# A change to a kernel

A Trainium2 kernel in raw Bass. Each change is traced through the code before it is run; then its result is given, and at the end why.

## The inputs

From the reference program:

~~~python
kernel_name = 'mk_conv_preact_d2_conv_nchw256_r2_5adcac'
_drawn_inputs = setup_inputs
def setup_inputs(seed: int=0):
    np.random.seed(seed)
    _w = jnp.asarray
    def _rec_inputs():
        import jax
        import jax.numpy as jnp
        _gk = jax.random.key(seed)
        x = -0.0003929 + 0.9999 * jax.random.normal(jax.random.fold_in(_gk, 1), (16, 128, 32, 32), jnp.float32)
        return x
    x = _rec_inputs()
    def _L0_conv_setup():
        import jax, jax.numpy as jnp
        import numpy as np
        from jax import lax
        BN_EPS = 1e-05
        key = jax.random.key(seed)
        ks = jax.random.split(key, 4)
        B, C1, H, W = (16, 128, 32, 32)
        E, C2, K = (4, 128, 3)
        x = jax.random.normal(ks[0], (B, C1, H, W), dtype=jnp.float32)
        w_route = jax.random.normal(ks[1], (E, C1), dtype=jnp.float32) * 0.02
        b_route = jnp.zeros((E,), dtype=jnp.float32)
        w_experts = jax.random.normal(ks[2], (E, C2, C1, K, K), dtype=jnp.float32) * 0.02
        bn_gamma = jnp.ones((C2,), dtype=jnp.float32)
        bn_beta = jnp.zeros((C2,), dtype=jnp.float32)
        bn_mean = jnp.zeros((C2,), dtype=jnp.float32)
        bn_var = jnp.ones((C2,), dtype=jnp.float32)
        return {'x': x, 'w_route': w_route, 'b_route': b_route, 'w_experts': w_experts, 'bn_gamma': bn_gamma, 'bn_beta': bn_beta, 'bn_mean': bn_mean, 'bn_var': bn_var}
    _L0_conv_all = _L0_conv_setup()
    _L0_conv_in = {k: v for k, v in _L0_conv_all.items() if k in ('w_route', 'b_route', 'w_experts', 'bn_gamma', 'bn_beta', 'bn_mean', 'bn_var')}
    del _L0_conv_all
    def _L1_conv_setup():
        import jax, jax.numpy as jnp
        import numpy as np
        key = jax.random.key(seed)
        kx, kw = jax.random.split(key)
        x = jax.random.normal(kx, (32, 128, 56, 56), dtype=jnp.float32)
        W = jax.random.normal(kw, (128, 128, 3, 3), dtype=jnp.float32)
        return {'x': x, 'W': W}
    _L1_conv_all = _L1_conv_setup()
    _L1_conv_in = {k: v for k, v in _L1_conv_all.items() if k in ('W',)}
    del _L1_conv_all
    return {'x': x, 'L0_conv_w_route': _L0_conv_in['w_route'], 'L0_conv_b_route': _L0_conv_in['b_route'], 'L0_conv_w_experts': _L0_conv_in['w_experts'], 'L0_conv_bn_gamma': _L0_conv_in['bn_gamma'], 'L0_conv_bn_beta': _L0_conv_in['bn_beta'], 'L0_conv_bn_mean': _L0_conv_in['bn_mean'], 'L0_conv_bn_var': _L0_conv_in['bn_var'], 'L1_conv_W': _L1_conv_in['W']}
def setup_inputs(seed=0):
    import zlib
    import numpy as np
    out = dict(_drawn_inputs(seed))
    spreads = {'L0_conv_b_route': (0.0, 0.381),
     'L0_conv_bn_gamma': (1.0, 0.2),
     'L0_conv_bn_beta': (0.0, 0.1),
     'L0_conv_bn_mean': (0.0, 0.1),
     'L0_conv_bn_var': (1.0, 0.2)}
    factors = {'L0_conv_w_route': 52.774}
    for name, (base, spread) in spreads.items():
        noise = np.random.default_rng([zlib.crc32(name.encode()), seed]).standard_normal(out[name].shape)
        drawn = base * np.exp(spread * noise) if base else spread * noise
        out[name] = jnp.asarray(drawn.astype(out[name].dtype))
    for name, factor in factors.items():
        out[name] = (out[name] * factor).astype(out[name].dtype)
    return out
~~~

## The kernel

This version passes the check below. Parts that the changes do not touch are left out, as marked.

~~~python
from contextlib import ExitStack
import numpy as np
import concourse.bass as bass
from concourse import mybir
F32 = mybir.dt.float32
F16 = mybir.dt.float16
I32 = mybir.dt.int32
ALU = mybir.AluOpType
ACT = mybir.ActivationFunctionType
B, C, H, W = 16, 128, 32, 32
E, K = 4, 3
HW = H * W
GSIZE = 4
PH = H + 2
KCO = K * C
BANK = 512
GN_EPS = 1e-5
BN_EPS = 1e-5
ACT_SCALE = 256.0
ROOT_HW = 32.0
TILES, TROWS = H // 4, 4
POINTS = 6
M1, M2, P1, P2, P0, PINF = range(POINTS)
INVERSE_SCALE = -1.0 / 6.0
# ... lines 25 to 42 stand in the diff
            return ctx.enter_context(nc.sbuf_tensor(name, shape, dt))
        def psum(name, shape):
            return ctx.enter_context(nc.psum_tensor(name, shape, F32))
        def sem(name):
# ... lines 47 to 56 stand in the diff
        minus = sb("minus", [C, BANK])
        sums = sb("sums", [C, TILES, 2, W])
        diffs = sb("diffs", [C, TILES, 2, W])
# ... lines 60 to 65 left out
        ws_raw = sb("ws_raw", [C, K * KCO])
        ws = sb("ws", [C, K * KCO], F16)
        prm = sb("prm", [C, P_COLS])
# ... lines 69 to 77 stand in the diff
        bn_mscale = sb("bn_mscale", [C, 1])
        bn_shift = sb("bn_shift", [C, 1])
        bn_direct = sb("bn_direct", [C, 1])
# ... lines 81 to 93 stand in the diff
        ysum = sb("ysum", [C, B])
        zr = sb("zr", [C, B])
        pooled = sb("pooled", [C, B, E])
        th = sb("th", [C, B, E])
        route = sb("route", [C, B, E])
        pb = psum("pb", [C, TILES, 2, W])
        pa = psum("pa", [C, TILES, 2, W])
        pe_ = psum("pe_", [C, TILES, 2, W])
# ... lines 102 to 109 stand in the diff
        zeroed = sem("zeroed")
        gdist_ready = sem("gdist_ready")
        gge_ready = sem("gge_ready")
        gmat_ready = sem("gmat_ready")
        bn_ve_ready = sem("bn_ve_ready")
        bn_rs_ready = sem("bn_rs_ready")
# ... lines 116 to 133 stand in the diff
        th_ready = sem("th_ready")
        route_ready = sem("route_ready")
        xn_ready = sem("xn_ready")
        mix_first = sem("mix_first")
        mixed = sem("mixed")
# ... lines 139 to 142 left out
        v_ready = sem("v_ready")
        direct_ready = sem("direct_ready")
        m_ready = sem("m_ready")
# ... lines 146 to 161 left out
        ND = 1
# ... lines 163 to 168 stand in the diff
            return ap.rearrange("p t k w -> p (t k w)")
        def wait(eng, s, n):
            if n > 0:
                eng.wait_ge(s, n)
# ... lines 173 to 181 stand in the diff
            return (IN if c < LAG else MID), (2 if c < B else 1)
        def small_bank(c):
            return pc[:, c - 1, :] if c in (1, 2) else ps[:]
        def gnm(c, a, b):
            return small_bank(c)[:, 2 * c + a:2 * c + b]
        def gvar(c, a, b):
            return small_bank(c)[:, 64 + 2 * c + a:64 + 2 * c + b]
# ... lines 189 to 194 left out
        def wait_h(eng, i):
            if i == B - 1:
                eng.wait_ge(h_ready, h_before(i) + 2)
            elif i in DVE_RESIDUAL:
                eng.wait_ge(h_ready, h_before(i) + 1)
            else:
# ... lines 201 to 207 stand in the diff
                return ((BANK, BANK + BANK // 2), (0, BANK), (BANK + BANK // 2, HW))
            return ((0, BANK), (BANK, HW))
# ... lines 210 to 218 left out
        def _(sp):
            def load(i):
# ... lines 221 to 228 stand in the diff
            load_row(G0, 0)
            load_row(G2, 2)
            load(2)
            load(3)
            sp.dma_start(ws_raw[:], ws_v).then_inc(ws_loaded, 16)
            for i in range(4, B):
                sp.wait_ge(x_loaded[i - 3], 16)
# ... lines 236 to 249 left out
        def _(pool):
            g = nc.gpsimd
            def power(c):
                a, b = cols(c)
                pool.wait_ge(ve_ready, c + 1)
                g.tensor_tensor(rstd[:, c, a:b], ve[:, c, a:b], nhalf[:, a:b], ALU.pow).then_inc(rstd_ready, 1)
            def residual(i):
                pool.wait_ge(silu_ready, silus(i))
                g.dma_start(img(i), flat3(y[i % 2][:]), accum_op=ALU.add).then_inc(added[i % 2], 16)
            def add_output(i):
                pool.wait_ge(h_stored[i], 16)
                pool.wait_ge(evacuated, i + 1)
# ... lines 262 to 270 stand in the diff
            g.tensor_tensor(bn_rs[:], bn_ve[:], nhalf[:, 0:1], ALU.pow).then_inc(bn_rs_ready, 1)
            for c in range(LAG):
# ... lines 273 to 283 left out
        def _(pe):
# ... lines 285 to 288 left out
            def group_means(c):
                a, b = cols(c)
                if b > IN:
                    pe.wait_ge(nm_in_ready, c + 1)
# ... lines 293 to 328 stand in the diff
                    c0, c1 = reach(kx, 0, W, W)
                    mm = mm_(bank[:, :, j, c0:c1], weights[:, kx * C:(kx + 1) * C],
                             V[t % 2][:, :, k, c0 + kx - 1:c1 + kx - 1], start=(n == 0), stop=(n == K - 1))
                return mm
# ... lines 333 to 340 left out
            def plus_points(t):
# ... lines 342 to 344 left out
                for j, k in enumerate((P1, P2)):
                    pe.wait_ge(kernel_ready, 4 * r + k + 1)
                    mm = point(t, pa, j, k, UM[t % 2][:, k, :])
                mm.then_inc(m_ready, 1)
            def end_points(t):
                r = rank(t)
# ... lines 351 to 357 stand in the diff
                r0, r1 = reach(ky, first // W, last // W, H)
                c0, c1 = reach(kx, 0, W, W)
                rows = conv_psum(first, last).rearrange("p (h w) -> p h w", w=W)
                mm = mm_(rows[:, r0 - first // W:r1 - first // W, c0:c1], ws[:, tap * C:(tap + 1) * C],
# ... lines 362 to 372 left out
            def sign_conv_last():
                i = B - 1
                one, two, three = out_parts(i)
                for part, (first, last) in ((0, two), (0, one), (1, one), (1, two), (0, three), (1, three)):
# ... lines 377 to 384 left out
                    if part == 0 and (first, last) == three:
                        pe.wait_ge(sums_ready, 2 * (B - ND))
                    for tap in TAP_ORDER:
                        product(i, part, tap, first, last)
            pe.wait_ge(zeroed, 2)
            warm(WARM[0])
# ... lines 391 to 423 stand in the diff
                    sign_conv_last()
# ... lines 425 to 437 stand in the diff
            activation = nc.scalar.activation
            def mean_in(i):
                act.wait_ge(x_loaded[i], 16)
                wait(act, nm_in_ready, i)
                activation(junk["mean"][:], img(i), ACT.Identity, scale=-1.0 / (HW * ROOT_HW),
                           accum_out=nm[:, i, IN:IN + 1]).then_inc(nm_in_ready, 1)
            def var_in(i):
                act.wait_ge(nm_in_ready, i + 1)
                wait(act, var_in_ready, i)
                activation(junk["var"][:], img(i), ACT.Square, bias=nm[:, i, IN:IN + 1], scale=1.0 / ROOT_HW,
                           accum_out=var[:, i, IN:IN + 1]).then_inc(var_in_ready, 1)
# ... lines 449 to 453 left out
            def var_mid(i):
                c = i + LAG
                wait_h(act, i)
                act.wait_ge(nm_mid_ready, i + 1)
                wait(act, var_mid_ready, i)
                activation(junk["mid"][:], img(i), ACT.Square, bias=nm[:, c, MID:MID + 1], scale=1.0 / ROOT_HW,
                           accum_out=var[:, c, MID:MID + 1]).then_inc(var_mid_ready, 1)
# ... lines 461 to 478 stand in the diff
                act.wait_ge(logits_ready, i + 1)
                activation(th[:, i, :], logits(i), ACT.Tanh, scale=0.5).then_inc(th_ready, 1)
                act.wait_ge(th_ready, i + 1)
# ... lines 482 to 499 stand in the diff
            def copy_minus(t):
                r = rank(t)
                act.wait_ge(m_ready, 3 * r + 1)
                wait(act, sums_ready, 2 * r)
                activation(minus[:], flat3(pb[:]), ACT.Copy).then_inc(minus_ready, 1)
            def silu(i):
# ... lines 506 to 511 left out
                elif i < B - 1:
                    act.wait_ge(y_ready, 4 * (rank(i) + 1))
                    activation(flat3(y[i % 2][:]), flat3(y[i % 2][:]), ACT.Silu, bias=bn_shift[:, 0:1],
                               scale=bn_tiles[:, 0:1], accum_out=ysum[:, i:i + 1]).then_inc(silu_ready, 1)
                else:
                    for half in range(2):
                        act.wait_ge(y_ready, 4 * rank(i) + 4 + 2 * half)
                        part = flat3(y[i % 2][:, half * (TILES // 2):(half + 1) * (TILES // 2), :, :])
                        activation(part, part, ACT.Silu, bias=bn_shift[:, 0:1], scale=bn_tiles[:, 0:1]) \
# ... lines 521 to 527 stand in the diff
                    activation(hi[i % 2][:, first:last, :], img(i).rearrange("p (h w) -> p h w", h=H)[:, first:last, :],
                               ACT.Identity, bias=nbias[:, c, MID:MID + 1], scale=rstd[:, c, MID:MID + 1]) \
                        .then_inc(hi_ready, 1)
            def split_hn(i):
                c = i + LAG
                wait(act, lo_ready, i)
                activation(hn[:], img(i), ACT.Identity, bias=nbias[:, c, MID:MID + 1],
                           scale=rstd[:, c, MID:MID + 1]).then_inc(hn_ready, 1)
            def evacuate(i):
                act.wait_ge(conv_ready, 2 * (i + 1))
# ... lines 538 to 596 stand in the diff
        def _(dve):
# ... lines 598 to 616 stand in the diff
                v.tensor_tensor(bn_full[:], bn_rs[:], prm[:, P_GAMMA:P_GAMMA + 1], ALU.mult).then_inc(bn_ready, 1)
                dve.wait_ge(bn_ready, 1)
                v.tensor_tensor(bn_mscale[:], bn_full[:], prm[:, P_MEAN:P_MEAN + 1], ALU.mult).then_inc(bn_ready, 1)
                v.tensor_scalar(bn_direct[:], bn_full[:], 1.0 / ACT_SCALE, None, ALU.mult).then_inc(bn_ready, 1)
                v.tensor_scalar(bn_tiles[:], bn_full[:], INVERSE_SCALE / ACT_SCALE, None, ALU.mult) \
                 .then_inc(bn_ready, 1)
# ... lines 623 to 665 stand in the diff
                if e == 1:
# ... lines 667 to 678 stand in the diff
                                       op0=ALU.mult, op1=ALU.add).then_inc(even_ready, 1)
# ... lines 680 to 686 stand in the diff
                 .then_inc(kernel_ready, 1)
                dve.wait_ge(even_ready, 2 * r + 2)
                v.scalar_tensor_tensor(out=um[:, first + 1, :], in0=u[:, G1, :], scalar=2.0 * sign,
                                       in1=even[:, 1, :], op0=ALU.mult, op1=ALU.add).then_inc(kernel_ready, 1)
# ... lines 691 to 700 stand in the diff
            def transform(i):
                if i < ND or i >= B:
# ... lines 703 to 717 left out
            def inverse_sums(t):
                r = rank(t)
                dve.wait_ge(minus_ready, r + 1)
                dve.wait_ge(m_ready, 3 * r + 2)
                v.tensor_tensor(flat3(sums[:]), flat3(pa[:]), minus[:], ALU.add).then_inc(sums_ready, 1)
                v.tensor_tensor(flat3(diffs[:]), flat3(pa[:]), minus[:], ALU.subtract).then_inc(sums_ready, 1)
# ... lines 724 to 739 left out
            def inverse_outer(t):
                r, yt = rank(t), y[t % 2]
                dve.wait_ge(outer_ready, 2 * r + 2)
                dve.wait_ge(m_ready, 3 * r + 3)
                for a, b in ((0, TILES // 2), (TILES // 2, TILES)) if t == B - 1 else ((0, TILES),):
                    for k, row, scale in ((0, 0, K_ZERO), (1, 3, K_INF)):
                        v.scalar_tensor_tensor(out=yt[:, a:b, row, :], in0=pe_[:, a:b, k, :], scalar=scale,
                                               in1=outer[:, a:b, k, :], op0=ALU.mult, op1=ALU.add) \
                         .then_inc(y_ready, 1)
            def residual(i):
                dve.wait_ge(silu_ready, silus(i))
                v.tensor_tensor(img(i), flat3(y[i % 2][:]), img(i), ALU.add).then_inc(h_ready, 1)
            def residual_last():
                i = B - 1
                for half in range(2):
                    dve.wait_ge(silu_ready, i + 1 + half)
                    part = img(i)[:, half * BANK:(half + 1) * BANK]
                    rows = flat3(y[i % 2][:, half * (TILES // 2):(half + 1) * (TILES // 2), :, :])
# ... lines 758 to 764 stand in the diff
                dve.wait_ge(hi_ready, i + 1 + (i == B - 1))
                if i >= 2:
                    dve.wait_ge(conv_ready, 2 * (i - 1))
                v.tensor_tensor(flat(lo[i % 2][:]), hn[:], flat(hi[i % 2][:]), ALU.subtract).then_inc(lo_ready, 1)
            def output_part(i, n):
                first, last = out_parts(i)[n]
                dve.wait_ge(conv_ready, 2 * i + 1 + n)
                part = img(i)[:, first:last]
# ... lines 773 to 856 stand in the diff
    from concourse.bass_utils import run_bass_kernel_spmd
# ... lines 858 to 872 left out
~~~

## The check

Each version is built for the chip and then run in the instruction-level simulator with its race detector on. The run must end, and the outputs must be finite and agree with the reference within bounds. A version can fail by a data race, a semaphore race, a deadlock, NaN or inf, wrong values, a read of memory that it has not written, or a refusal by the build. The simulator fills memory that was never written with NaN and refuses most reads of bytes that still belong to an earlier tile.

## Change 1, to the kernel above

~~~diff
--- before.py
+++ after.py
@@ -25,18 +25,21 @@
 K_ZERO, K_INF = -1.5, -6.0
 G0, G2, G1 = 0, 1, 2
 KX_ORDER = (1, 0, 2)
+DIRECT_PARTS = ((G1, (1,)), (G1, (0, 2)), (G0, (0, 1, 2)), (G2, (0, 1, 2)))
 TAP_ORDER = (4, 3, 5, 1, 0, 2, 7, 6, 8)
 MID, IN = 0, 1
 LAG = 3
 CHAINS = B + LAG
 LATE = 2
-WARM = (9, 4)
+RING = 3
+QUARTERS = 4
+WARM = (7, 3)
 P_GAMMA, P_BETA, P_MEAN, P_VAR, P_WROUTE, P_BROUTE, P_COLS = 0, 1, 2, 3, 4, 8, 12
 def build(nc, x, w_experts, w_sign, params, out):
     x_v = x.rearrange("b c h w -> b c (h w)")
     out_v = out.rearrange("b c h w -> b c (h w)")
     we_v = w_experts.rearrange("p k e x o -> p k e (x o)")
-    x_halves = x.rearrange("b c (s h) w -> b s c (h w)", s=2)
+    x_quarters = x.rearrange("b c (s h) w -> b s c (h w)", s=QUARTERS)
     ws_v = w_sign.rearrange("p y x o -> p (y x o)")
     with ExitStack() as ctx:
         def sb(name, shape, dt=F32):
@@ -47,10 +50,10 @@
             return ctx.enter_context(nc.semaphore(name))
         X = sb("X", [C, B * HW])
         we = sb("we", [C, E, K, KCO])
-        U = [sb(f"U{p}", [C, K, KCO]) for p in range(2)]
+        U = [sb(f"U{p}", [C, K, KCO]) for p in range(RING)]
         UM = [sb(f"UM{p}", [C, 4, KCO]) for p in range(2)]
         even = sb("even", [C, 2, KCO])
-        xn = [sb(f"xn{p}", [C, PH, W]) for p in range(2)]
+        xn = [sb(f"xn{p}", [C, PH, W]) for p in range(RING)]
         e_rows = sb("e_rows", [C, TILES, TROWS, W])
         f_rows = sb("f_rows", [C, TILES, 2, W])
         V = [sb(f"V{p}", [C, TILES, POINTS, W]) for p in range(2)]
@@ -69,9 +72,10 @@
         ones = sb("ones", [C, C])
         gdist = sb("gdist", [C, C], I32)
         gge = sb("gge", [C, C])
+        gsum = sb("gsum", [C, C])
         gmat = sb("gmat", [C, C])
-        gmat_hw = sb("gmat_hw", [C, C])
         nhalf = sb("nhalf", [C, 2])
+        epsilon = sb("epsilon", [C, 1])
         bn_ve = sb("bn_ve", [C, 1])
         bn_rs = sb("bn_rs", [C, 1])
         bn_full = sb("bn_full", [C, 1])
@@ -81,13 +85,15 @@
         bn_tiles = sb("bn_tiles", [C, 1])
         bshare = sb("bshare", [C, E])
         wroute = sb("wroute", [C, E])
-        halves = {i: sb(f"halves{i}", [C, 2, 6]) for i in (0, 1, B - 1)}
+        parts = {i: sb(f"parts{i}", [C, n, 6]) for i, n in ((0, QUARTERS), (1, 2), (B - 1, 2))}
         agg = {i: sb(f"agg{i}", [C, 2]) for i in (0, 1, B - 1)}
         junk = {n: sb(f"junk_{n}", [C, HW]) for n in ("mean", "var", "mid")}
         warm_out = sb("warm_out", [C, 1])
         nm = sb("nm", [C, CHAINS, 2])
         var = sb("var", [C, CHAINS, 2])
+        dev = sb("dev", [C, B])
         dev2 = sb("dev2", [C, CHAINS, 2])
+        spread = sb("spread", [C, CHAINS, 2])
         ve = sb("ve", [C, CHAINS, 2])
         rstd = sb("rstd", [C, CHAINS, 2])
         nbias = sb("nbias", [C, CHAINS, 2])
@@ -102,8 +108,8 @@
         pc = psum("pc", [C, 2, BANK])
         pd = psum("pd", [C, 2, BANK])
         ps = psum("ps", [C, BANK])
-        x_half_loaded = sem("x_half_loaded")
-        x_loaded = [sem(f"x_loaded{i}") for i in range(B)]
+        x_quarter_loaded = [sem(f"x_quarter_loaded{q}") for q in range(QUARTERS)]
+        x_loaded = {i: sem(f"x_loaded{i}") for i in range(1, B)}
         we_loaded = [sem(f"we_loaded{g}") for g in range(K)]
         ws_loaded = sem("ws_loaded")
         prm_loaded = sem("prm_loaded")
@@ -116,18 +122,21 @@
         bn_ready = sem("bn_ready")
         route_prm_ready = sem("route_prm_ready")
         ws_ready = sem("ws_ready")
-        halves_ready = sem("halves_ready")
+        parts_ready = sem("parts_ready")
         agg_ready = sem("agg_ready")
         nm_in_ready = sem("nm_in_ready")
         nm_mid_ready = sem("nm_mid_ready")
         var_in_ready = sem("var_in_ready")
         var_mid_ready = sem("var_mid_ready")
         gnm_ready = sem("gnm_ready")
+        dev_ready = sem("dev_ready")
         dev2_ready = sem("dev2_ready")
+        spread_ready = sem("spread_ready")
         gvar_ready = sem("gvar_ready")
         ve_ready = sem("ve_ready")
         rstd_ready = sem("rstd_ready")
-        nbias_ready = sem("nbias_ready")
+        nbias_mid_ready = sem("nbias_mid_ready")
+        nbias_in_ready = sem("nbias_in_ready")
         zr_ready = sem("zr_ready")
         pooled_ready = sem("pooled_ready")
         logits_ready = sem("logits_ready")
@@ -163,6 +172,9 @@
         DVE_RESIDUAL = (0, B - 2, B - 1)
         def img(i):
             return X[:, i * HW:(i + 1) * HW]
+        def quarter(q):
+            n = HW // QUARTERS
+            return img(0)[:, q * n:(q + 1) * n]
         def flat(ap):
             return ap.rearrange("p a b -> p (a b)")
         def flat3(ap):
@@ -173,9 +185,13 @@
         def rank(t):
             return max(t - ND, 0)
         def mixes_before(t):
-            return K * (E - 1) * min(t, ND) + (E - 1) * rank(t)
+            return len(DIRECT_PARTS) * (E - 1) * min(t, ND) + (E - 1) * rank(t)
         def firsts_before(t):
-            return K * min(t, ND) + rank(t)
+            return len(DIRECT_PARTS) * min(t, ND) + rank(t)
+        def kernel_part(u, part):
+            g, taps = DIRECT_PARTS[part]
+            row = u[:, g, :].rearrange("p (k n) -> p k n", k=K)
+            return row[:, taps[0]:taps[-1] + 1:max(taps[-1] - taps[0], 2) if len(taps) == 2 else 1, :]
         def direct_bank(i):
             return (pc, pd)[i + 2 - ND]
         def cols(c):
@@ -201,7 +217,7 @@
                 eng.wait_ge(added[i % 2], 16 * (dma_added_before(i) + 1))
         def silus(i):
             return i + 1 + (i == B - 1)
-        def dev2s(c):
+        def columns_to(c):
             return sum(cols(k)[1] - cols(k)[0] for k in range(c + 1))
         def out_parts(i):
             if i == B - 1:
@@ -221,8 +237,8 @@
                 sp.dma_start(img(i), x_v[i, :, :]).then_inc(x_loaded[i], 16)
             def load_row(slot, row):
                 sp.dma_start(we[:, :, slot, :], we_v[:, row, :, :]).then_inc(we_loaded[slot], 16)
-            sp.dma_start(img(0)[:, 0:BANK], x_halves[0, 0, :, :]).then_inc(x_half_loaded, 16)
-            sp.dma_start(img(0)[:, BANK:HW], x_halves[0, 1, :, :]).then_inc(x_loaded[0], 16)
+            for q in (0, 2):
+                sp.dma_start(quarter(q), x_quarters[0, q, :, :]).then_inc(x_quarter_loaded[q], 16)
             sp.dma_start(prm[:], params).then_inc(prm_loaded, 16)
             load(1)
             load_row(G1, 1)
@@ -262,9 +278,10 @@
                 g.dma_start(out_v[i, :, :], ev[i % 2][:], accum_op=ALU.add).then_inc(out_added[i % 2], 16)
             g.memset(nhalf[:], -0.5).then_inc(zeroed, 1)
             g.memset(ones[:], 1.0).then_inc(zeroed, 1)
+            g.memset(epsilon[:], GN_EPS / ACT_SCALE ** 2).then_inc(zeroed, 1)
             g.iota(gdist[:], [[GSIZE, C // GSIZE], [0, GSIZE]], base=0, channel_multiplier=-1) \
              .then_inc(gdist_ready, 1)
-            for p in range(2):
+            for p in range(RING):
                 g.memset(xn[p][:, 0:PH:PH - 1, :], 0.0).then_inc(zeroed, 1)
             pool.wait_ge(zeroed, 1)
             pool.wait_ge(bn_ve_ready, 1)
@@ -293,36 +310,33 @@
                 if a == MID:
                     pe.wait_ge(nm_mid_ready, c - LAG + 1)
                 if c > 2:
-                    last = 1 if c == 3 else c
-                    pe.wait_ge(nbias_ready, last)
-                    pe.wait_ge(zr_ready, min(last, B))
-                    pe.wait_ge(th_ready, min(last, B))
-                mm_(gnm(c, a, b), gmat[:], nm[:, c, a:b], start=True, stop=True).then_inc(gnm_ready, 1)
+                    wait(pe, nbias_mid_ready, c - LAG)
+                    pe.wait_ge(nbias_in_ready, min(c, B))
+                    pe.wait_ge(dev_ready, min(c, B))
+                    pe.wait_ge(th_ready, min(c, B))
+                mm_(gnm(c, a, b), gsum[:], nm[:, c, a:b], start=True, stop=True).then_inc(gnm_ready, 1)
             def group_vars(c):
                 a, b = cols(c)
-                if b > IN:
-                    pe.wait_ge(var_in_ready, c + 1)
-                if a == MID:
-                    pe.wait_ge(var_mid_ready, c - LAG + 1)
-                pe.wait_ge(dev2_ready, dev2s(c))
-                mm_(gvar(c, a, b), gmat[:], var[:, c, a:b], start=True, stop=False)
-                mm_(gvar(c, a, b), gmat_hw[:], dev2[:, c, a:b], start=False, stop=True).then_inc(gvar_ready, 1)
+                pe.wait_ge(spread_ready, columns_to(c))
+                mm_(gvar(c, a, b), gmat[:], spread[:, c, a:b], start=True, stop=True).then_inc(gvar_ready, 1)
             def route_logits(i):
                 pe.wait_ge(pooled_ready, i + 1)
                 mm_(logits(i), ones[:], pooled[:, i, :], start=True, stop=True).then_inc(logits_ready, 1)
-            def direct_part(i, n, half):
-                slot, ky = ((G1, 1), (G0, 0), (G2, 2))[n]
-                pe.wait_ge(xn_ready, 1 if i == n == half == 0 else i + 2)
-                pe.wait_ge(mixed, mixes_before(i) + (E - 1) * (n + 1))
+            def direct_part(i, part, half):
+                slot, taps = DIRECT_PARTS[part]
+                ky = {G0: 0, G1: 1, G2: 2}[slot]
+                last = part == len(DIRECT_PARTS) - 1
+                pe.wait_ge(xn_ready, 1 if i == part == half == 0 else i + 2)
+                pe.wait_ge(mixed, mixes_before(i) + (E - 1) * (part + 1))
                 r0, r1 = reach(ky, half * (H // 2), (half + 1) * (H // 2), H)
                 rows = direct_bank(i)[:, half, :].rearrange("p (h w) -> p h w", w=W)
-                for kx in KX_ORDER:
+                for kx in taps:
                     c0, c1 = reach(kx, 0, W, W)
                     mm = mm_(rows[:, r0 - half * (H // 2):r1 - half * (H // 2), c0:c1],
-                             U[i % 2][:, slot, kx * C:(kx + 1) * C],
-                             xn[i % 2][:, r0 + ky:r1 + ky, c0 + kx - 1:c1 + kx - 1],
-                             start=(n == 0 and kx == KX_ORDER[0]), stop=(n == K - 1 and kx == KX_ORDER[-1]))
-                if n == K - 1:
+                             U[i % RING][:, slot, kx * C:(kx + 1) * C],
+                             xn[i % RING][:, r0 + ky:r1 + ky, c0 + kx - 1:c1 + kx - 1],
+                             start=(part == 0), stop=(last and kx == taps[-1]))
+                if last:
                     mm.then_inc(direct_ready, 1)
             def point(t, bank, j, k, weights):
                 for n, kx in enumerate(KX_ORDER):
@@ -351,7 +365,7 @@
                 pe.wait_ge(v_ready, 5 * r + 5)
                 wait(pe, y_ready, 4 * r)
                 for j, (k, slot) in enumerate(((P0, G0), (PINF, G2))):
-                    mm = point(t, pe_, j, k, U[t % 2][:, slot, :])
+                    mm = point(t, pe_, j, k, U[t % RING][:, slot, :])
                 mm.then_inc(m_ready, 1)
             def product(i, part, tap, first, last):
                 ky, kx = tap // K, tap % K
@@ -391,33 +405,34 @@
             pe.wait_ge(gmat_ready, 2)
             group_means(0)
             group_vars(0)
+            route_logits(0)
             group_means(1)
             group_vars(1)
-            route_logits(0)
-            route_logits(1)
             warm(WARM[1])
             direct_part(0, 0, 0)
             direct_part(0, 0, 1)
             direct_part(0, 1, 0)
+            route_logits(1)
+            direct_part(0, 1, 1)
+            direct_part(0, 2, 0)
             group_means(2)
-            direct_part(0, 1, 1)
+            direct_part(0, 2, 1)
             group_vars(2)
-            direct_part(0, 2, 0)
+            direct_part(0, 3, 0)
             route_logits(2)
-            direct_part(0, 2, 1)
+            direct_part(0, 3, 1)
             for t in range(1, B + 1):
+                c = t + LAG - 1
                 if t < B:
                     minus_points(t)
                     if t == 1:
-                        group_means(t + LAG - 1)
+                        group_means(c)
                     else:
-                        group_vars(t + LAG - 1)
+                        group_vars(c)
                     plus_points(t)
                     if t == 1:
-                        group_vars(t + LAG - 1)
+                        group_vars(c)
                     end_points(t)
-                    if t + LAG - 1 < B:
-                        route_logits(t + LAG - 1)
                 if t == 1:
                     pe.wait_ge(ws_ready, 1)
                 if t == B:
@@ -425,13 +440,15 @@
                 else:
                     sign_half(t - 1, 0, 0)
                     sign_half(t - 1, 0, 1)
+                    if c < B:
+                        route_logits(c)
                     if t == B - 1:
-                        group_means(t + LAG)
+                        group_means(c + 1)
                     sign_half(t - 1, 1, 0)
                     if t < B - 1:
-                        group_means(t + LAG)
+                        group_means(c + 1)
                     else:
-                        group_vars(t + LAG)
+                        group_vars(c + 1)
                     sign_half(t - 1, 1, 1)
         @block.scalar
         def _(act):
@@ -461,18 +478,44 @@
             def deviations(c):
                 a, b = cols(c)
                 act.wait_ge(gnm_ready, c + 1)
+                if b > IN:
+                    act.wait_ge(nm_in_ready, c + 1)
+                    act.wait_ge(var_in_ready, c + 1)
+                if a == MID:
+                    act.wait_ge(nm_mid_ready, c - LAG + 1)
+                    act.wait_ge(var_mid_ready, c - LAG + 1)
                 for k in range(a, b):
                     activation(dev2[:, c, k:k + 1], gnm(c, k, k + 1), ACT.Square, bias=nm[:, c, k:k + 1],
-                               scale=-1.0).then_inc(dev2_ready, 1)
+                               scale=-1.0 / ROOT_HW).then_inc(dev2_ready, 1)
+                for k in range(a, b):
+                    act.wait_ge(dev2_ready, columns_to(c) - (b - 1 - k))
+                    activation(spread[:, c, k:k + 1], dev2[:, c, k:k + 1], ACT.Identity, bias=var[:, c, k:k + 1],
+                               scale=float(HW)).then_inc(spread_ready, 1)
+            def variance(c):
+                a, b = cols(c)
+                act.wait_ge(gvar_ready, c + 1)
+                activation(ve[:, c, a:b], gvar(c, a, b), ACT.Identity, bias=epsilon[:, 0:1],
+                           scale=1.0 / ACT_SCALE ** 2).then_inc(ve_ready, 1)
+            def bias(c, k):
+                act.wait_ge(rstd_ready, c + 1)
+                activation(nbias[:, c, k:k + 1], gnm(c, k, k + 1), ACT.Copy,
+                           scale=rstd[:, c, k:k + 1]).then_inc((nbias_mid_ready, nbias_in_ready)[k], 1)
+            def deviation_in(i):
+                activation(dev[:, i:i + 1], gnm(i, IN, IN + 1), ACT.Identity, bias=nm[:, i, IN:IN + 1],
+                           scale=-1.0 / ROOT_HW).then_inc(dev_ready, 1)
+            def pooled_plane(i):
+                act.wait_ge(dev_ready, i + 1)
+                activation(zr[:, i:i + 1], dev[:, i:i + 1], ACT.Copy, scale=rstd[:, i, IN:IN + 1]) \
+                    .then_inc(zr_ready, 1)
             def normalise(i):
-                act.wait_ge(nbias_ready, i + 1)
-                if i - 2 >= ND:
-                    act.wait_ge(v_ready, 5 * (rank(i - 2) + 1))
-                elif i - 2 >= 0:
-                    act.wait_ge(direct_ready, 2 * (i - 1))
+                act.wait_ge(nbias_in_ready, i + 1)
+                if i - RING >= ND:
+                    act.wait_ge(v_ready, 5 * (rank(i - RING) + 1))
+                elif i - RING >= 0:
+                    act.wait_ge(direct_ready, 2 * (i - RING + 1))
                 normalise_rows(i, 0, H)
             def normalise_rows(i, first, last):
-                activation(xn[i % 2][:, 1 + first:1 + last, :],
+                activation(xn[i % RING][:, 1 + first:1 + last, :],
                            img(i).rearrange("p (h w) -> p h w", h=H)[:, first:last, :], ACT.Identity,
                            bias=nbias[:, i, IN:IN + 1], scale=rstd[:, i, IN:IN + 1]).then_inc(xn_ready, 1)
             def routing(i):
@@ -482,18 +525,19 @@
                 activation(route[:, i, :], th[:, i, :], ACT.Copy, bias=0.5, scale=0.5).then_inc(route_ready, 1)
             def mix(i):
                 act.wait_ge(route_ready, i + 1)
-                if i - 2 >= ND:
-                    act.wait_ge(m_ready, 3 * (rank(i - 2) + 1))
-                elif i - 2 >= 0:
-                    act.wait_ge(direct_ready, 2 * (i - 1))
+                if i - RING >= ND:
+                    act.wait_ge(m_ready, 3 * (rank(i - RING) + 1))
+                elif i - RING >= 0:
+                    act.wait_ge(direct_ready, 2 * (i - RING + 1))
                 for g in range(K):
                     act.wait_ge(we_loaded[g], 16)
-                activation(flat(U[i % 2][:]), flat(we[:, 0, :, :]), ACT.Copy,
+                activation(flat(U[i % RING][:]), flat(we[:, 0, :, :]), ACT.Copy,
                            scale=route[:, i, 0:1]).then_inc(mix_first, 1)
-            def mix_first_row(i, g):
+            def mix_first_part(i, part):
                 act.wait_ge(route_ready, i + 1)
-                act.wait_ge(we_loaded[g], 16)
-                activation(U[i % 2][:, g, :], we[:, 0, g, :], ACT.Copy, scale=route[:, i, 0:1]).then_inc(mix_first, 1)
+                act.wait_ge(we_loaded[DIRECT_PARTS[part][0]], 16)
+                activation(kernel_part(U[i % RING], part), kernel_part(we[:, 0, :, :], part), ACT.Copy,
+                           scale=route[:, i, 0:1]).then_inc(mix_first, 1)
             def sign_weights():
                 act.wait_ge(ws_loaded, 16)
                 activation(ws[:], ws_raw[:], ACT.Sign).then_inc(ws_ready, 1)
@@ -521,7 +565,7 @@
                             .then_inc(silu_ready, 1)
             def split_hi(i):
                 c = i + LAG
-                act.wait_ge(nbias_ready, c + 1)
+                act.wait_ge(nbias_mid_ready, i + 1)
                 if i >= 2:
                     act.wait_ge(conv_ready, 2 * (i - 1))
                 for first, last in ((0, H // 2 + 1), (H // 2 + 1, H)) if i == B - 1 else ((0, H),):
@@ -538,59 +582,81 @@
                 if i >= 2:
                     act.wait_ge(out_added[i % 2], 16 * (i // 2))
                 activation(ev[i % 2][:], flat(pc[:]), ACT.Copy, scale=1.0 / ACT_SCALE).then_inc(evacuated, 1)
+            for q in (1, 3):
+                act.dma_start(quarter(q), x_quarters[0, q, :, :]).then_inc(x_quarter_loaded[q], 16)
             act.wait_ge(zeroed, 1)
             activation(warm_out[:], nhalf[:, 0:1], ACT.Silu)
-            act.wait_ge(zeroed, 4)
-            act.wait_ge(nm_in_ready, 1)
+            act.wait_ge(zeroed, 3 + RING)
             deviations(0)
-            act.wait_ge(nm_in_ready, 2)
-            deviations(1)
-            act.wait_ge(nbias_ready, 1)
+            deviation_in(0)
+            variance(0)
+            bias(0, IN)
+            pooled_plane(0)
             normalise_rows(0, 0, H // 2 + 1)
             routing(0)
-            mix_first_row(0, G1)
+            mix_first_part(0, 0)
+            deviations(1)
+            mix_first_part(0, 1)
+            deviation_in(1)
             normalise_rows(0, H // 2 + 1, H)
-            mix_first_row(0, G0)
-            mix_first_row(0, G2)
+            variance(1)
+            mix_first_part(0, 2)
+            pooled_plane(1)
+            bias(1, IN)
+            normalise(1)
+            mix_first_part(0, 3)
             routing(1)
-            normalise(1)
             mix(1)
             mean_in(2)
             var_in(2)
             deviations(2)
+            deviation_in(2)
             mean_in(3)
-            sign_weights()
+            variance(2)
+            pooled_plane(2)
+            bias(2, IN)
             normalise(2)
             routing(2)
-            var_in(3)
+            mix(2)
             silu(0)
             mean_mid(0)
-            mix(2)
+            var_in(3)
             for t in range(1, B):
+                c = t + LAG - 1
                 if t == 1:
                     copy_minus(t)
-                    var_mid(t - 1)
-                    deviations(t + LAG - 1)
+                var_mid(t - 1)
+                deviations(c)
+                if t == 1:
+                    sign_weights()
                 else:
-                    var_mid(t - 1)
-                    deviations(t + LAG - 1)
                     copy_minus(t)
+                variance(c)
                 if t >= 2:
                     evacuate(t - 2)
+                if c < B:
+                    deviation_in(c)
+                bias(c, MID)
                 split_hi(t - 1)
+                if c < B:
+                    pooled_plane(c)
+                    bias(c, IN)
                 split_hn(t - 1)
-                if t + 2 < B:
-                    normalise(t + 2)
-                    routing(t + 2)
+                if c < B:
+                    normalise(c)
                 silu(t)
                 if t < B - 1:
                     mean_mid(t)
-                if t + 2 < B:
-                    mix(t + 2)
-                if t + LAG < B:
-                    mean_in(t + LAG)
-                    var_in(t + LAG)
+                if c + 1 < B:
+                    mean_in(c + 1)
+                if c < B:
+                    routing(c)
+                    mix(c)
+                if c + 1 < B:
+                    var_in(c + 1)
             deviations(CHAINS - 1)
+            variance(CHAINS - 1)
+            bias(CHAINS - 1, MID)
             split_hi(B - 1)
             split_hn(B - 1)
         @block.vector
@@ -598,19 +664,19 @@
             v = nc.vector
             def group_matrix():
                 dve.wait_ge(gdist_ready, 1)
-                v.tensor_scalar(gge[:], gdist[:], -float(GSIZE - 1), 1.0 / GSIZE, ALU.is_ge, ALU.mult) \
+                v.tensor_scalar(gge[:], gdist[:], -float(GSIZE - 1), ROOT_HW / GSIZE, ALU.is_ge, ALU.mult) \
                  .then_inc(gge_ready, 1)
                 dve.wait_ge(gge_ready, 1)
-                v.scalar_tensor_tensor(out=gmat[:], in0=gdist[:], scalar=0.0, in1=gge[:], op0=ALU.is_le,
+                v.scalar_tensor_tensor(out=gsum[:], in0=gdist[:], scalar=0.0, in1=gge[:], op0=ALU.is_le,
                                        op1=ALU.mult).then_inc(gmat_ready, 1)
                 dve.wait_ge(gmat_ready, 1)
-                v.tensor_scalar(gmat_hw[:], gmat[:], float(HW), None, ALU.mult).then_inc(gmat_ready, 1)
+                v.tensor_scalar(gmat[:], gsum[:], 1.0 / ROOT_HW, None, ALU.mult).then_inc(gmat_ready, 1)
             def parameters():
                 dve.wait_ge(prm_loaded, 16)
                 v.tensor_scalar(bn_ve[:], prm[:, P_VAR:P_VAR + 1], BN_EPS, None, ALU.add).then_inc(bn_ve_ready, 1)
                 v.tensor_scalar(bshare[:], prm[:, P_BROUTE:P_BROUTE + E], 1.0 / C, None, ALU.mult) \
                  .then_inc(route_prm_ready, 1)
-                v.tensor_scalar(wroute[:], prm[:, P_WROUTE:P_WROUTE + E], ROOT_HW / ACT_SCALE, None, ALU.mult) \
+                v.tensor_scalar(wroute[:], prm[:, P_WROUTE:P_WROUTE + E], -ROOT_HW / ACT_SCALE, None, ALU.mult) \
                  .then_inc(route_prm_ready, 1)
             def batch_norm():
                 dve.wait_ge(bn_rs_ready, 1)
@@ -623,43 +689,30 @@
                 dve.wait_ge(bn_ready, 2)
                 v.tensor_tensor(bn_shift[:], prm[:, P_BETA:P_BETA + 1], bn_mscale[:], ALU.subtract) \
                  .then_inc(bn_ready, 1)
-            def half_stats(i, half):
-                v.bn_stats(halves[i][:, half, :], img(i)[:, half * BANK:(half + 1) * BANK]).then_inc(halves_ready, 1)
+            def part_stats(i, n):
+                size = HW // parts[i].shape[1]
+                v.bn_stats(parts[i][:, n, :], img(i)[:, n * size:(n + 1) * size]).then_inc(parts_ready, 1)
             def aggregate(i, c, k, nm_ready, var_ready):
-                n = 1 + (0, 1, B - 1).index(i)
-                dve.wait_ge(halves_ready, 2 * n)
-                v.bn_aggr(agg[i][:], halves[i][:]).then_inc(agg_ready, 1)
-                dve.wait_ge(agg_ready, n)
+                dve.wait_ge(parts_ready, {0: QUARTERS, 1: QUARTERS + 2, B - 1: QUARTERS + 4}[i])
+                v.bn_aggr(agg[i][:], parts[i][:]).then_inc(agg_ready, 1)
+                dve.wait_ge(agg_ready, 1 + (0, 1, B - 1).index(i))
                 v.tensor_scalar(nm[:, c, k:k + 1], agg[i][:, 0:1], -1.0 / ROOT_HW, None, ALU.mult) \
                  .then_inc(nm_ready, 1)
                 v.tensor_scalar(var[:, c, k:k + 1], agg[i][:, 1:2], 1.0, None, ALU.mult).then_inc(var_ready, 1)
-            def variance(c):
-                a, b = cols(c)
-                dve.wait_ge(gvar_ready, c + 1)
-                v.tensor_scalar(ve[:, c, a:b], gvar(c, a, b), 1.0 / ACT_SCALE ** 2, GN_EPS / ACT_SCALE ** 2,
-                                ALU.mult, ALU.add).then_inc(ve_ready, 1)
-            def biases(c):
-                a, b = cols(c)
-                dve.wait_ge(rstd_ready, c + 1)
-                v.scalar_tensor_tensor(out=nbias[:, c, a:b], in0=gnm(c, a, b), scalar=ROOT_HW,
-                                       in1=rstd[:, c, a:b], op0=ALU.mult, op1=ALU.mult).then_inc(nbias_ready, 1)
-                if c < B:
-                    v.scalar_tensor_tensor(out=zr[:, c:c + 1], in0=gnm(c, IN, IN + 1), scalar=nm[:, c, IN:IN + 1],
-                                           in1=rstd[:, c, IN:IN + 1], op0=ALU.subtract, op1=ALU.mult) \
-                     .then_inc(zr_ready, 1)
             def pool_routes(c):
                 if c < B:
                     dve.wait_ge(zr_ready, c + 1)
                     v.scalar_tensor_tensor(out=pooled[:, c, :], in0=wroute[:], scalar=zr[:, c:c + 1], in1=bshare[:],
                                            op0=ALU.mult, op1=ALU.add).then_inc(pooled_ready, 1)
-            def mix_row(i, n):
-                g = (G1, G0, G2)[n]
-                dve.wait_ge(mix_first, K * i + n + 1)
+            def mix_part(i, part):
+                n = len(DIRECT_PARTS) * i + part
+                dve.wait_ge(mix_first, n + 1)
                 for e in range(1, E):
                     if e > 1:
-                        dve.wait_ge(mixed, mixes_before(i) + (E - 1) * n + e - 1)
-                    v.scalar_tensor_tensor(out=U[i % 2][:, g, :], in0=we[:, e, g, :], scalar=route[:, i, e:e + 1],
-                                           in1=U[i % 2][:, g, :], op0=ALU.mult, op1=ALU.add).then_inc(mixed, 1)
+                        dve.wait_ge(mixed, (E - 1) * n + e - 1)
+                    u = kernel_part(U[i % RING], part)
+                    v.scalar_tensor_tensor(out=u, in0=kernel_part(we[:, e, :, :], part), scalar=route[:, i, e:e + 1],
+                                           in1=u, op0=ALU.mult, op1=ALU.add).then_inc(mixed, 1)
             def mix(i, e):
                 if i < ND or i >= B:
                     return
@@ -667,12 +720,12 @@
                     dve.wait_ge(mix_first, firsts_before(i) + 1)
                 else:
                     dve.wait_ge(mixed, mixes_before(i) + e - 1)
-                v.scalar_tensor_tensor(out=flat(U[i % 2][:]), in0=flat(we[:, e, :, :]), scalar=route[:, i, e:e + 1],
-                                       in1=flat(U[i % 2][:]), op0=ALU.mult, op1=ALU.add).then_inc(mixed, 1)
+                v.scalar_tensor_tensor(out=flat(U[i % RING][:]), in0=flat(we[:, e, :, :]), scalar=route[:, i, e:e + 1],
+                                       in1=flat(U[i % RING][:]), op0=ALU.mult, op1=ALU.add).then_inc(mixed, 1)
             def even_rows(i):
                 if i < ND or i >= B:
                     return
-                u = U[i % 2]
+                u = U[i % RING]
                 dve.wait_ge(mixed, mixes_before(i + 1))
                 v.tensor_tensor(even[:, 0, :], u[:, G0, :], u[:, G2, :], ALU.add).then_inc(even_ready, 1)
                 v.scalar_tensor_tensor(out=even[:, 1, :], in0=u[:, G2, :], scalar=4.0, in1=u[:, G0, :],
@@ -680,7 +733,7 @@
             def kernel_rows(i, sign):
                 if i < ND or i >= B:
                     return
-                u, um, r = U[i % 2], UM[i % 2], rank(i)
+                u, um, r = U[i % RING], UM[i % 2], rank(i)
                 first = M1 if sign < 0 else P1
                 dve.wait_ge(even_ready, 2 * r + 1)
                 v.tensor_tensor(um[:, first, :], even[:, 0, :], u[:, G1, :], ALU.subtract if sign < 0 else ALU.add) \
@@ -691,10 +744,10 @@
             def transform_sums(i):
                 if i < ND or i >= B:
                     return
-                rows = lambda first: xn[i % 2][:, first:first + H, :].rearrange("p (t k) w -> p t (k w)", k=TROWS)
+                rows = lambda first: xn[i % RING][:, first:first + H, :].rearrange("p (t k) w -> p t (k w)", k=TROWS)
                 dve.wait_ge(xn_ready, i + 2)
-                v.scalar_tensor_tensor(out=flat3(e_rows[:]), in0=flat(xn[i % 2][:, 0:H, :]), scalar=-4.0,
-                                       in1=flat(xn[i % 2][:, 2:2 + H, :]), op0=ALU.mult, op1=ALU.add) \
+                v.scalar_tensor_tensor(out=flat3(e_rows[:]), in0=flat(xn[i % RING][:, 0:H, :]), scalar=-4.0,
+                                       in1=flat(xn[i % RING][:, 2:2 + H, :]), op0=ALU.mult, op1=ALU.add) \
                  .then_inc(e_ready, 1)
                 v.tensor_tensor(f_rows[:].rearrange("p t k w -> p t (k w)"), rows(2)[:, :, W:3 * W],
                                 rows(0)[:, :, W:3 * W], ALU.subtract).then_inc(f_ready, 1)
@@ -758,7 +811,7 @@
                     v.tensor_tensor(part, rows, part, ALU.add).then_inc(h_ready, 1)
                 for half in range(2):
                     dve.wait_ge(h_ready, h_before(i) + half + 1)
-                    half_stats(i, half)
+                    part_stats(i, half)
                 aggregate(i, CHAINS - 1, MID, nm_mid_ready, var_mid_ready)
             def low_part(i):
                 dve.wait_ge(hn_ready, i + 1)
@@ -773,84 +826,59 @@
                 v.scalar_tensor_tensor(out=part, in0=conv_psum(first, last), scalar=1.0 / ACT_SCALE, in1=part,
                                        op0=ALU.mult, op1=ALU.add).then_inc(out_ready, 1)
             group_matrix()
-            dve.wait_ge(x_half_loaded, 16)
-            half_stats(0, 0)
-            dve.wait_ge(x_loaded[0], 16)
-            half_stats(0, 1)
+            for q in range(QUARTERS):
+                dve.wait_ge(x_quarter_loaded[q], 16)
+                part_stats(0, q)
             aggregate(0, 0, IN, nm_in_ready, var_in_ready)
             parameters()
+            dve.wait_ge(route_prm_ready, 2)
             dve.wait_ge(x_loaded[1], 16)
-            half_stats(1, 0)
-            half_stats(1, 1)
+            part_stats(1, 0)
+            pool_routes(0)
+            part_stats(1, 1)
             aggregate(1, 1, IN, nm_in_ready, var_in_ready)
-            variance(0)
-            dve.wait_ge(route_prm_ready, 2)
-            biases(0)
-            pool_routes(0)
-            variance(1)
-            biases(1)
+            mix_part(0, 0)
+            mix_part(0, 1)
+            batch_norm()
+            mix_part(0, 2)
             pool_routes(1)
-            batch_norm()
-            mix_row(0, 0)
-            mix_row(0, 1)
-            mix_row(0, 2)
+            mix_part(0, 3)
             transform_sums(1)
             transform(1)
             mix(1, 1)
-            variance(2)
             mix(1, 2)
-            biases(2)
+            mix(1, 3)
             pool_routes(2)
-            mix(1, 3)
             even_rows(1)
             kernel_rows(1, -1)
             kernel_rows(1, 1)
-            transform_sums(2)
-            transform(2)
-            residual(0)
-            mix(2, 1)
             for t in range(1, B):
-                c = t + LAG - 1
+                transform_sums(t + 1)
                 if t == 1:
-                    variance(c)
-                    inverse_sums(t)
-                    biases(c)
-                    pool_routes(c)
-                    inverse_inner(t)
-                    inverse_outer(t)
-                    mix(t + 1, 2)
-                    low_part(t - 1)
-                    mix(t + 1, 3)
-                    even_rows(t + 1)
-                    kernel_rows(t + 1, -1)
-                    kernel_rows(t + 1, 1)
-                else:
+                    residual(0)
+                transform(t + 1)
+                if t > 1:
                     mix(t + 1, 1)
-                    mix(t + 1, 2)
-                    mix(t + 1, 3)
-                    even_rows(t + 1)
-                    variance(c)
-                    kernel_rows(t + 1, -1)
-                    biases(c)
-                    pool_routes(c)
-                    kernel_rows(t + 1, 1)
-                    inverse_sums(t)
-                    inverse_inner(t)
-                    inverse_outer(t)
-                    low_part(t - 1)
-                transform_sums(t + 2)
-                if t in DVE_RESIDUAL and ND <= t < B - 1:
-                    residual(t)
-                transform(t + 2)
-                if t == B - 1:
-                    residual_last()
-                    variance(CHAINS - 1)
-                    biases(CHAINS - 1)
-                    output_part(B - 2, 0)
-                    output_part(B - 2, 1)
-                    low_part(B - 1)
-                    for n in range(len(out_parts(B - 1))):
-                        output_part(B - 1, n)
+                if t - 1 in DVE_RESIDUAL and t - 1 >= ND:
+                    residual(t - 1)
+                inverse_sums(t)
+                inverse_inner(t)
+                inverse_outer(t)
+                if t == 1:
+                    mix(t + 1, 1)
+                low_part(t - 1)
+                mix(t + 1, 2)
+                pool_routes(t + LAG - 1)
+                mix(t + 1, 3)
+                even_rows(t + 1)
+                kernel_rows(t + 1, -1)
+                kernel_rows(t + 1, 1)
+            residual_last()
+            output_part(B - 2, 0)
+            output_part(B - 2, 1)
+            low_part(B - 1)
+            for n in range(len(out_parts(B - 1))):
+                output_part(B - 1, n)
 def kernel(x, L0_conv_w_route, L0_conv_b_route, L0_conv_w_experts, L0_conv_bn_gamma, L0_conv_bn_beta,
            L0_conv_bn_mean, L0_conv_bn_var, L1_conv_W):
     import concourse.bacc as bacc
~~~

### Trace

1. The diff in order.
   - Constants: `DIRECT_PARTS`, `RING = 3`, `QUARTERS = 4`, and shorter `WARM`. `U` and `xn` grow to three slots.
   - `gmat_hw` becomes `gsum`. New: `epsilon`, `dev`, `spread`, `parts`.
   - Semaphores: four `x_quarter_loaded`, plus `dev_ready` and `spread_ready`. `nbias_ready` splits into mid and in.
   - Loads of image 0 are split over SP and ACT. Pool adds one memset for `epsilon` and one for `xn[2]`.
   - PE: `group_means` uses `gsum` and new waits, `group_vars` becomes one matmul, `direct_part` has four parts, and the logits move.
   - ACT takes over `variance`, `bias`, `deviation_in` and `pooled_plane`, and its schedule is rewritten. DVE loses `variance` and `biases` and is reordered.

2. Arithmetic. `nm` is -m/32 and `gsum` holds 32/4 inside a group, so `gnm` = -mg. `dev2` = (mg/32 - m/32)², and `spread` = 1024·dev2 + var = (m-mg)² + var. `gmat` = 8/32 = 1/4, so `gvar` is the group variance. `ve` = (gvar + eps)/65536, with `epsilon` as the bias. `nbias` = -mg·rstd. `zr` = -(m-mg)/32·rstd times `-ROOT_HW / ACT_SCALE` gives (m-mg)·rstd/256, the old value. The values hold.

3. First writes. `zeroed` gets nhalf, ones, epsilon and three xn borders, which is 6. ACT waits `3 + RING` = 6 before `variance(0)`, so `epsilon` is written. `x_loaded[0]` is gone. SP waits on `x_loaded[i - 3]` from i=4, index 1, and `mean_in` starts at i=2. Image 0 readers follow the DVE waits on all four quarters through `nm_in_ready` and `rstd_ready`. `parts_ready` thresholds are 4, 6 and 8, matching 4+2+2 increments.

4. Part slices. Taps (1,) give 1:2:1, taps (0,2) give 0:3:2 and three taps give 0:3:1. Part 0 with kx=1, ky=1 covers the entire half bank with start, so later parts accumulate on written bits. `mixed` reaches 12 for image 0 and `mixes_before(2)` = 15. `firsts_before(1)+1` = 5, which is four part writes and then `mix(1)`.

5. Ring reuse. `normalise(3)` overwrites `xn[0]` after `direct_ready` 2, and `normalise(4)` overwrites `xn[1]` after `v_ready` 5. `mix(4)` overwrites `U[1]` after `m_ready` 3. PE waits for the kernel rows before those products, so the DVE reads of U are covered too. For `UM` and `V`, DVE has passed `m_ready` of t-1 in the preceding `inverse_outer` before it writes for t+1.

6. Could the prologue deadlock? ACT `routing(0)` needs `route_logits(0)`, which sits before `group_means(1)` and needs `pool_routes(0)`, placed after `part_stats(1, 0)`. `route_logits(1)` needs `pool_routes(1)`, which needs `mix_first` 3, from `mix_first_part(0, 2)`, ahead of `routing(1)`. `routing(2)` needs pooled 3, which follows `mix(1,3)`. No cycle appears.

7. Middle trip t=2, c=4. `group_means(4)` at t=1 waits nbias_mid 1, nbias_in 4, dev 4, th 4, nm_in 5 and nm_mid 2. ACT supplies all of them at t=1 once `rstd_ready` comes from Pool, whose loop order is left out. `group_vars(4)` needs spread columns 3+2+2 = 7, and `deviations(4)` gives the seventh. At the end, `group_means(17)` needs `nm_mid_ready` 15. `residual(14)` runs at DVE trip 15 without needing PE beyond y(14). `group_means(18)` needs 16, from `residual_last`, whose silu needs only products already issued. The counts close.

8. PSUM banks matter now that ACT reads more of them. `small_bank` gives `ps` for c=0, `pc` bank 0 for c=1 and `pc` bank 1 for c=2. The Trainium skill's PSUM page says two engines on one bank and quadrant at once collide, even at disjoint columns, and that guarding goes by bank and quadrant, not by address.

9. In the steady loop, is `deviation_in(c)` ordered with `group_vars(c)`? `variance(c)` comes first on ACT and waits `gvar_ready`, so PE has finished. Is `bias(c, IN)` ordered with `route_logits(c)`? DVE runs `low_part(t-1)` before `pool_routes(t+2)`. It waits `hn_ready` from `split_hn(t-1)`, which ACT issues after that bias. Both pairs are closed.

10. The prologue differs. ACT issues `deviations(0)`, `deviation_in(0)`, `variance(0)`. PE's `group_vars(0)` waits only `pe.wait_ge(spread_ready, columns_to(c))`, that is 1, raised inside `deviations(0)`. It then writes `ps` columns 65:66 while `deviation_in(0)` may be reading `gnm(0, IN, IN + 1)`, column 1 of the same bank on all partitions. `dev_ready` is consulted by PE only in `group_means` for c>2. Nothing orders the two.

11. The pattern repeats. `deviation_in(1)` against `group_vars(1)` shares pc bank 0, and `deviation_in(2)` against `group_vars(2)` shares pc bank 1. `pooled_plane(1)` precedes `bias(1, IN)`, and `pool_routes(1)` waits only zr 2. If `logits` sits in the small bank (its line is left out), `route_logits(1)` is unordered with that bias too. In the old code `group_vars` waited for every `dev2` read, and the other `gnm` reads came after `gvar`, so these pairs were ordered.

12. Bytes do not overlap in step 10, so only bank-level tracking objects. The added SBUF is about 9 KiB, and the full total cannot be formed from the printed lines.

13. Forecast: values and counts appear sound. The one open fault is the unordered PE write and ACT read in one PSUM bank at c=0, repeated at c=1 and c=2. A bank conflict is the likeliest first failure. A pass remains quite possible if bytes alone are compared or the accesses miss each other in time.

Verdict before the run: it fails with a data race (chance of passing: 48 in 100).

### Result

The version failed with a data race.

~~~text
PsumBankConflict: PSUM bank conflict (core 0): PE WRITE(ps) and the earlier Activation READ(ps) both use PSUM bank 7, partitions 0-31, and nothing orders them: the earlier instruction is Activation instruction #6 and engine PE is only synchronized with Activation instructions through #5.
Prior Instruction I-1552 : ACT Activation out=[dt.float32@dev_set:[[16, 128], [1, 1]]] in=[dt.float32@ps_set+1:[[512, 128], [1, 1]], dt.float32@nm_set+1:[[38, 128], [1, 1]], -0.03125, 0] func=ActivationFunctionType.Identity  update:S[dev_ready]++1
Current Instruction I-259 :  PE Matmult wait:S[spread_ready]>=1 out=[dt.float32@ps_set+65:[[512, 128], [1, 1]]] in=[dt.float32@spread_set+1:[[38, 128], [1, 1]], dt.float32@gmat_set:[[128, 128], [1, 128]]] start_tensor_calc=True stop_tensor_calc=True tile_size=(128, 128) tile_position=(0, 0)  update:S[gvar_ready]++1
~~~

## Trying a fix

Step 10: `deviation_in(0)` is Activation #6, unwaited; `spread_ready` >= 1 covers only #5, and both instructions use bank 7. `group_vars` must also await `dev_ready` for c<3. Also mended: `pooled_plane(1)` and `pooled_plane(2)` read `rstd` before its wait, and `normalise_rows(0, ...)` reads `nbias` unwaited.

~~~diff
--- before.py
+++ after.py
@@ -319,4 +319,6 @@
                 a, b = cols(c)
                 pe.wait_ge(spread_ready, columns_to(c))
+                if c < LAG:
+                    pe.wait_ge(dev_ready, c + 1)
                 mm_(gvar(c, a, b), gmat[:], spread[:, c, a:b], start=True, stop=True).then_inc(gvar_ready, 1)
             def route_logits(i):
@@ -593,4 +595,5 @@
             bias(0, IN)
             pooled_plane(0)
+            act.wait_ge(nbias_in_ready, 1)
             normalise_rows(0, 0, H // 2 + 1)
             routing(0)
@@ -602,6 +605,6 @@
             variance(1)
             mix_first_part(0, 2)
+            bias(1, IN)
             pooled_plane(1)
-            bias(1, IN)
             normalise(1)
             mix_first_part(0, 3)
@@ -614,6 +617,6 @@
             mean_in(3)
             variance(2)
+            bias(2, IN)
             pooled_plane(2)
-            bias(2, IN)
             normalise(2)
             routing(2)
~~~

For c below `LAG`, `deviation_in(c)` precedes `variance(c)` on ACT, so the added wait closes the bank conflict without a cycle; a wait for every c would deadlock. With `bias` first, its `rstd_ready` wait covers `pooled_plane`, and `zr_ready` orders that bank read before `route_logits`. The thresholds match single increments, and no space is added. The remaining risk is a hidden fault resting on left-out lines, such as the bank of `warm` or the Pool order. Chance of passing: 77 in 100.

The patched version passed the check.

The run confirms that the patched version has no conflict left that the check sees; it was not run on a chip. The `dev_ready` wait cures the fault. It gives up an overlap: `group_vars(1)` now waits behind `mix_first_part(0, 1)`, which ACT issues before `deviation_in(1)`. No run tested the `nbias_in_ready` wait or the two swaps alone. That `zr_ready` protects a bank before `route_logits` rests on the left-out `logits` line.

## Why change 1 failed

The deciding rule comes from the message and the Trainium skill's PSUM page: two engines must be ordered per bank and quadrant, not per byte.

The two unreported gaps fall under another rule: an instruction needs its input's producer covered by a wait, its own or an earlier one on its engine, and a producer on the same engine needs a wait or an explicit drain too. Before the change `act.wait_ge(nbias_ready, 1)` covered the `nbias` read, and `biases` on DVE waited for `rstd_ready` before it computed `zr`.

A run on a chip could go wrong: the PSUM page gives status 1004 and wrong data for a read that collides with a TensorE write. Whether the two overlap in time here was not run.

The trace in hindsight. Step 10 decided it, with the bank, columns 65 and 1, and the wait for 1 all correct. Step 13 is false in "The one open fault": `normalise_rows(0, 0, H // 2 + 1)` lacks the wait on `nbias_in_ready`, and `pooled_plane(1)` and `pooled_plane(2)` wait only for `dev_ready` while Pool writes `rstd`. Step 11 saw the order of `pooled_plane(1)` and `bias(1, IN)` but tested only the bank. The patched version has none of these, nor the repeats at c = 1 and c = 2. The result settles step 12's doubt: the check tracks banks. Step 7 leaned on Pool's left-out loop and step 11 on the left-out `logits` line, as both said.

To carry over. When PSUM reads move to another engine, check each against the accesses of the other engines to the same bank and quadrant, reads included. Where PE writes next, ask whether a semaphore that PE waits on is raised after the last such read. Also list the waits that lived in the removed code, here those for `nbias` and `rstd`.
